# A change to a kernel

A Trainium2 kernel in raw Bass. Each change is traced through the code before it is run; then its result is given, and at the end why.

## The inputs

The reference program's inputs, by name, type and shape:

~~~text
L0_attn_x: float32 [4, 2048, 256]
L0_attn_rkv_w: float32 [1536, 256]
L0_attn_out_w: float32 [256, 512]
L0_attn_time_decay: float32 [256]
L0_attn_time_first: float32 [256]
L0_attn_time_decay_rev: float32 [256]
L0_attn_time_first_rev: float32 [256]
L0_ffn_gate_w: float32 [32, 256]
L0_ffn_gate_b: float32 [32]
L0_ffn_w1: float32 [32, 257, 1024]
L0_ffn_w2: float32 [32, 1025, 256]
L1_attn_wq: float32 [256, 256]
L1_attn_wk: float32 [256, 256]
L1_attn_wv: float32 [256, 256]
L1_ffn_router_prob: float32 [4, 512, 4]
L1_ffn_norm_w: float32 [256]
L1_ffn_norm_b: float32 [256]
L1_ffn_q_w: float32 [256, 256]
L1_ffn_q_b: float32 [256]
L1_ffn_k_w: float32 [256, 256]
L1_ffn_k_b: float32 [256]
L1_ffn_v_w: float32 [256, 256]
L1_ffn_v_b: float32 [256]
L1_ffn_o_w: float32 [256, 256]
L1_ffn_o_b: float32 [256]
~~~

## The kernel

This version passes the check below. Parts that the changes do not touch are left out, as marked.

~~~python
from contextlib import ExitStack
import concourse.bass as bass
from concourse import mybir
F32 = mybir.dt.float32
F32R = mybir.dt.float32r
ALU = mybir.AluOpType
ACT = mybir.ActivationFunctionType
AX_X = mybir.AxisListType.X
P = 128
B, T, D = 4, 2048, 256
TOK = B * T
GT = 512
J = GT // P
NG = TOK // GT
CC = D // P
EPS = 1e-5
def wait(eng, sem, value, step=None):
    if isinstance(value, int):
        if value > 0:
            eng.wait_ge(sem, value)
        return
    eng.wait_ge(sem, value)
    if step is not None:
        eng.sem_inc(step, 1)
# ... lines 25 to 37 left out
    def __init__(self, eng, sem, per_round, step=None):
        self.eng, self.sem, self.per, self.step = eng, sem, per_round, step
# ... lines 40 to 48 left out
    def link(self, ins, apart=False):
# ... lines 50 to 53 left out
class Mem:
    def __init__(self, nc, ctx, tag):
        self.nc, self.ctx, self.tag, self.sems = nc, ctx, tag, []
        ctx.callback(self.clear)
    def clear(self):
        self.nc.clear_and_free_semaphores(self.sems)
        self.nc.all_engine_barrier()
    def sb(self, name, shape, dt=F32):
        return self.ctx.enter_context(self.nc.sbuf_tensor(f"{self.tag}_{name}", shape, dt))
    def ps(self, name, shape, dt=F32):
        return self.ctx.enter_context(self.nc.psum_tensor(f"{self.tag}_{name}", shape, dt))
    def sem(self, name):
        self.sems.append(self.nc.alloc_semaphore(name=f"{self.tag}_{name}"))
        return self.sems[-1]
def group(v, g):
    if isinstance(g, int):
        return v[g]
    n = len(v.shape)
    axes = " ".join("abcdef"[:n - 1])
    return v[bass.ds(g, 1)].rearrange(f"o {axes} -> (o a) {' '.join('abcdef'[1:n - 1])}")
def tokens(ap):
    return ap.rearrange("(g j p) n -> g p j n", j=J, p=P)
# ... lines 76 to 78 left out
        ins = nc.vector.bn_stats(stats[:, j, :], src[:, j, :])
    ch.link(ins, apart=True)
    for j in range(J):
        ins = nc.vector.bn_aggr(mv[:, j, :], stats[:, j, :])
# ... lines 83 to 88 left out
        ins = nc.vector.tensor_scalar(dst[:, j, :], src[:, j, :], mv[:, j, 0:1], rstd[:, j:j + 1],
                                      ALU.subtract, ALU.mult)
# ... lines 91 to 94 left out
        X = [m.sb(f"X{u}", [P, J, D]) for u in range(2)]
        XN = [m.sb(f"XN{u}", [P, J, D]) for u in range(2)]
        XT = [m.sb(f"XT{u}", [P, CC, GT]) for u in range(2)]
# ... lines 98 to 101 left out
        nhalf = m.sb("nhalf", [P, J])
        ident = m.sb("ident", [P, P])
        PT = [m.ps(f"PT{u}", [P, CC, GT]) for u in range(2)]
        loaded = [m.sem(f"loaded{u}") for u in range(2)]
        stored = [m.sem(f"stored{u}") for u in range(2)]
        const_ld, half_set, var_ready, rstd_ready, xn_ready = (m.sem(n) for n in (
            "const_ld", "half_set", "var_ready", "rstd_ready", "xn_ready"))
        turned, evac, dve_chain, pool_chain, dve_step, pool_step = (m.sem(n) for n in (
            "turned", "evac", "dve_chain", "pool_chain", "dve_step", "pool_step"))
        out_v = xnT_d.rearrange("c p (g t) -> g p c t", t=GT)
        block = ctx.enter_context(nc.Block())
        R = NG // 2
        @block.sync
        def _(sp):
            sp.dma_start(ident[:, :], ident_d).then_inc(const_ld, 16)
            def body(i):
                for u in range(2):
                    wait(sp, xn_ready, 2 * i + u - 1)
                    sp.dma_start(X[u][:, :, :], group(x_v, 2 * i + u)).then_inc(loaded[u], 16)
            peeled(sp, R, body)
# ... lines 122 to 174 left out
def phase_attention(nc, tag, H, DH, scale, qk_d, v_d, out_d, ident_d):
    N = B * H
    NBLK = T // P
    W = 512
# ... lines 179 to 182 left out
    VW = 32
# ... lines 184 to 255 left out
        ident = m.sb("ident", [P, P])
# ... lines 257 to 270 left out
        const_ld, preset, ring_put, ring_got, nm_ready, nmr_split, nmr_ready, mrow = (m.sem(n) for n in (
            "const_ld", "preset", "ring_put", "ring_got", "nm_ready", "nmr_split", "nmr_ready", "mrow"))
# ... lines 273 to 280 left out
        block = ctx.enter_context(nc.Block())
# ... lines 282 to 317 left out
            def store(it, s):
                wait(sp, norm_done, it + 1, sp_step)
                if TWO:
                    sp.dma_start(group(out_d, it), O[s % 2][:, :, :]).then_inc(ostored[s % 2], 16)
                    return
                for c in range(NCH):
                    sp.dma_start(group(out_d, it)[:, c * W:(c + 1) * W],
                                 O[s % 2][c * DH:(c + 1) * DH, :]).then_inc(ostored[s % 2], 16)
# ... lines 326 to 591 left out
def phase_wkv(nc, xnT_d, wT_d, decay_d, first_d, ident_d, ycat_d):
    TC = 1024
# ... lines 594 to 601 left out
        XT = [m.sb(f"XT{u}", [P, CC, T]) for u in range(2)]
# ... lines 603 to 606 left out
        ident = m.sb("ident", [P, P])
        PQ = [m.ps(f"PQ{q}", [P, TC]) for q in range(3)]
        NP = m.ps("NP", [P, TC])
        const_ld, w_exp, w_ready, proj, v_got, r_got, mscan, dd, relu, ex = (m.sem(n) for n in (
            "const_ld", "w_exp", "w_ready", "proj", "v_got", "r_got", "mscan", "dd", "relu", "ex"))
# ... lines 612 to 614 left out
        stored, x_ld = ([m.sem(f"{q}{u}") for u in range(2)] for q in ("stored", "x_ld"))
        x_v = xnT_d.rearrange("c p (b t) -> b p c t", t=T)
        y_v = ycat_d.rearrange("q p (b t) -> b q p t", t=T)
        block = ctx.enter_context(nc.Block())
# ... lines 619 to 637 left out
            def load(b):
                sp.dma_start(XT[b % 2][:, :, :], x_v[b]).then_inc(x_ld[b % 2], 16)
            def store(b, n):
                dr, h, c = UNITS[n]
                wait(sp, y_done, NU * b + n + 1)
                sp.dma_start(y_v[b][dr * CC + h, :, span(dr, c):span(dr, c) + TC],
                             Y[n % 2][:, :]).then_inc(stored[n % 2], 16)
# ... lines 645 to 732 left out
        def _(pool):
            for g in range(B * NU):
                s = g % 2
                wait(pool, p_done, g - 1)
                wait(pool, v_got, g + 1)
                wait(pool, carry, 3 * g + 2)
                wait(pool, ex, 4 * g + 2)
                nc.gpsimd.tensor_tensor(EV[s][:, :], E2S[s][:, :], V[s][:, :], ALU.mult).then_inc(pv, 1)
                wait(pool, n_put, g - 1)
                wait(pool, ex, 4 * g + 3)
                nc.gpsimd.tensor_tensor(T2[s][:, :], E2[s][:, :], V[s][:, :], ALU.mult).then_inc(pv, 1)
# ... lines 744 to 829 left out
EXPERTS = 32
HEADS1, DH1 = 16, 16
HEADS2, DH2 = 8, 32
def phase_rows(nc, tag, src_kind, src, x_d, xnew_d, ident_d, post_kind, post, xn_d=None):
    E4 = T // GT
    NL = 3 if post_kind == "sliced" else 2
    H, DH = (HEADS1, DH1) if post_kind == "rope" else (HEADS2, DH2)
    with ExitStack() as ctx:
        m = Mem(nc, ctx, tag)
        X = [m.sb(f"X{u}", [P, J, D]) for u in range(2)]
        XN = [m.sb(f"XN{u}", [P, J, D]) for u in range(2)]
        TMP = m.sb("TMP", [P, J, D])
        XT = [m.sb(f"XT{u}", [P, CC, GT]) for u in range(2)]
        stats, mv, veps, rstd = ([m.sb(f"{q}{k}", [P, J] + e) for k in range(NL)]
                                 for q, e in (("stats", [6]), ("mv", [2]), ("veps", []), ("rstd", [])))
        nhalf = m.sb("nhalf", [P, J])
        ident = m.sb("ident", [P, P])
        PT = m.ps("PT", [P, CC, GT])
        if src_kind != "heads":
            PA = m.ps("PA", [P, J, D])
# ... lines 850 to 862 left out
        else:
            VW = 32
            WQ = m.sb("WQ", [P, CC, 3 * D])
            HI = [m.sb(f"HI{u}", [P, 4, GT], F32R) for u in range(2)]
            LO = [m.sb(f"LO{u}", [P, 4, GT], F32R) for u in range(2)]
            VB = [m.sb(f"VB{u}", [P, H, J, VW]) for u in range(2)]
        if post_kind == "rope":
            ROPE = m.sb("ROPE", [P, T // P, 2, 2, DH // 2])
            RT = [m.sb(f"RT{k}", [P, 2, H, DH // 2]) for k in range(4)]
            QR = [m.sb(f"QR{u}", [P, J, 2, H, DH]) for u in range(2)]
            QF = [m.sb(f"QF{u}", [P, GT]) for u in range(2)]
            QK = [m.ps(f"QK{u}", [P, 2 * D]) for u in range(2)]
            PV = m.ps("PV", [P, 2, D])
            PQ = m.ps("PQ", [P, GT])
        if post_kind == "sliced":
# ... lines 878 to 882 left out
            PV = m.ps("PV", [P, J, D])
# ... lines 884 to 889 left out
        a_ld, x_ld, x_st, n_st, l_st = ([m.sem(f"{n}{u}") for u in range(2)]
# ... lines 891 to 896 left out
        block = ctx.enter_context(nc.Block())
        def a_tile(u, j):
            return PA[:, j, :] if src_kind != "heads" else A[u][:, :, j, :]
        def before(b, e, k=1):
# ... lines 901 to 906 left out
        def _(sp):
# ... lines 908 to 925 left out
            def load(b, e):
# ... lines 927 to 942 left out
            def store(b, e):
                g, u = E4 * b + e, e % 2
                wait(sp, xnew, g + 1, sstep)
                sp.dma_start(group(tokens(xnew_d), g), X[u][:, :, :]).then_inc(x_st[u], 16)
                if xn_d is not None:
                    wait(sp, xn_ready, g + 1, sstep)
                    sp.dma_start(group(tokens(xn_d), g), XN[u][:, :, :]).then_inc(n_st[u], 16)
            def store_post(b, e):
# ... lines 951 to 955 left out
                else:
                    wait(sp, split_done, 4 * g + 4, sstep)
                    qk = group(post[-2].rearrange("a l (b h) d t -> b a l (h d) t", b=B), b)
# ... lines 959 to 983 left out
        def _(pool):
# ... lines 985 to 1002 left out
            def split(b, e, ks):
                g, u = E4 * b + e, e % 2
                for k in ks:
                    if k == 0:
                        wait(pool, l_st[u], stored_by(b, e), pstep)
                    wait(pool, qk_got, 4 * g + k + 1, pstep)
                    nc.gpsimd.tensor_copy(HI[u][:, k, :], QF[k % 2][:, :]).then_inc(hi_done, 1)
                    wait(pool, hi_done, 4 * g + k + 1)
                    nc.gpsimd.tensor_tensor(LO[u][:, k, :], QF[k % 2][:, :], HI[u][:, k, :].bitcast(F32),
                                            ALU.subtract).then_inc(split_done, 1)
# ... lines 1013 to 1027 left out
        def _(pe):
            pe.wait_ge(const_ld, 16 * NCONST)
            def source(b, e):
# ... lines 1031 to 1044 left out
            def turn(b, e):
                g, u = E4 * b + e, e % 2
                S = XI if post_kind == "sliced" else XN
                wait(pe, inner, g + 1)
                wait(pe, xt, g)
                for c in range(CC):
                    for j in range(J):
                        ins = nc.tensor.transpose(PT[:, c, j * P:(j + 1) * P],
                                                  S[u][:, j, c * P:(c + 1) * P], ident[:, :])
                ins.then_inc(turned, 1)
            def project(b, e):
# ... lines 1056 to 1099 left out
            def turn_qk(b, e, k):
                g, u = E4 * b + e, e % 2
                a, c = divmod(k, CC)
                if k == 0:
                    wait(pe, post_done, J * (g + 1), pe_step)
                wait(pe, qk_got, 4 * g + k, pe_step)
                hs = slice(c * (H // CC), (c + 1) * (H // CC))
                for j in range(J):
                    ins = nc.tensor.transpose(PQ[:, j * P:(j + 1) * P], QR[u][:, j, a, hs, :], ident[:, :])
                ins.then_inc(qk_put, 1)
# ... lines 1110 to 1124 left out
        def _(act):
            act.wait_ge(const_ld, 16 * NCONST)
            def copy_turned(b, e):
                g, u = E4 * b + e, e % 2
                wait(act, turned, g + 1)
                if post_kind == "gate":
                    wait(act, proj, g - 1)
                else:
                    wait(act, vproj, V_PARTS * (g - 1))
                nc.scalar.activation(XT[u][:, :, :], PT[:, :, :], ACT.Copy).then_inc(xt, 1)
# ... lines 1135 to 1159 left out
            def take_qk(b, e, k):
                g = E4 * b + e
                wait(act, qk_put, 4 * g + k + 1)
                wait(act, split_done, 4 * g + k - 1)
                nc.scalar.activation(QF[k % 2][:, :], PQ[:, :], ACT.Copy).then_inc(qk_got, 1)
# ... lines 1165 to 1177 left out
        def _(dve):
# ... lines 1179 to 1198 left out
            def post_rope(b, e, js):
                g, u = E4 * b + e, e % 2
                for j in js:
                    blk = J * e + j
                    qk = QK[j % 2][:, :].rearrange("p (a h i r) -> p a h i r", a=2, h=H, r=2)
# ... lines 1204 to 1277 left out
def phase_sliced(nc, ao_d, x_d, xnew_d, xl_d, ident_d, w_d, bias_d, nw_d, nb_d, qk_d, v_d):
    E4 = T // GT
    NGR = B * E4
    H, DH = HEADS2, DH2
    NX = 3
    tag = "r6"
    with ExitStack() as ctx:
        m = Mem(nc, ctx, tag)
        A = [m.sb(f"A{u}", [P, HEADS1, J, DH1]) for u in range(NX)]
        X = [m.sb(f"X{u}", [P, J, D]) for u in range(NX)]
        XS, XN, XI = ([m.sb(f"{q}{u}", [P, J, D]) for u in range(2)] for q in ("XS", "XN", "XI"))
        XT = [m.sb(f"XT{u}", [P, CC, GT]) for u in range(2)]
        ST0, ST1 = (m.sb(q, [P, J, 6]) for q in ("ST0", "ST1"))
        MV0, MV1 = (m.sb(q, [P, J, 2]) for q in ("MV0", "MV1"))
        VE0, RS0 = (m.sb(q, [P, J]) for q in ("VE0", "RS0"))
        VE1 = m.sb("VE1", [P, 2, J])
        RS1 = [m.sb(f"RS1{u}", [P, 2, J]) for u in range(2)]
        NB0, NB1 = ([m.sb(f"{q}{u}", [P, J]) for u in range(2)] for q in ("NB0", "NB1"))
        nhalf = m.sb("nhalf", [P, 2, J])
        ident = m.sb("ident", [P, P])
        WQ, WS = (m.sb(q, [P, CC, 3 * D]) for q in ("WQ", "WS"))
# ... lines 1299 to 1304 left out
        HI = [m.sb(f"HI{u}", [P, 4, GT], F32R) for u in range(2)]
        LO = [m.sb(f"LO{u}", [P, 4, GT], F32R) for u in range(2)]
        VB = [m.sb(f"VB{u}", [P, H, J, DH]) for u in range(2)]
        PT = m.ps("PT", [P, CC, GT])
        PO = [m.ps(f"PO{a}", [P, CC, GT]) for a in range(2)]
        PV = m.ps("PV", [P, J, D])
        const_ld, half_set, stat0, stat1, var0, var1, eps0, eps1, rs0, rs1 = (m.sem(n) for n in (
            "const_ld", "half_set", "stat0", "stat1", "var0", "var1", "eps0", "eps1", "rs0", "rs1"))
        nb0_done, nb1_done, x_sum, xs_done, xn_done, xi_done, turned, xt, proj, vproj = (m.sem(n) for n in (
            "nb0_done", "nb1_done", "x_sum", "xs_done", "xn_done", "xi_done", "turned", "xt", "proj", "vproj"))
        hi_done, lo_done, v_done, nb_wide, w_scaled, b_put, b_done = (m.sem(n) for n in (
            "hi_done", "lo_done", "v_done", "nb_wide", "w_scaled", "b_put", "b_done"))
        a_ld, x_ld = ([m.sem(f"{n}{u}") for u in range(NX)] for n in ("a_ld", "x_ld"))
        xs_st, xn_st, l_st = ([m.sem(f"{n}{u}") for u in range(2)] for n in ("xs_st", "xn_st", "l_st"))
        block = ctx.enter_context(nc.Block())
# ... lines 1320 to 1322 left out
        def _(sp):
            def load(g):
                b, e = divmod(g, E4)
                u = g % NX
                ab = ao_d.rearrange("(b h) p n d -> b p h n d", b=B)[b]
                wait(sp, x_sum, g - NX + 1)
                sp.dma_start(A[u][:, :, :, :], ab[:, :, e * J:(e + 1) * J, :]).then_inc(a_ld[u], 16)
                wait(sp, xi_done, g - NX + 1)
                wait(sp, xs_done, g - NX + 1)
                wait(sp, xn_done, g - NX + 1)
                sp.dma_start(X[u][:, :, :], group(tokens(x_d), g)).then_inc(x_ld[u], 16)
            def store(g):
                u = g % 2
                wait(sp, xs_done, g + 1)
                sp.dma_start(group(tokens(xnew_d), g), XS[u][:, :, :]).then_inc(xs_st[u], 16)
                wait(sp, xn_done, g + 1)
                sp.dma_start(group(tokens(xl_d), g), XN[u][:, :, :]).then_inc(xn_st[u], 16)
            def store_qkv(g):
                b, e = divmod(g, E4)
                u = g % 2
                qk = qk_d.rearrange("a l (b h) d t -> b a l (h d) t", b=B)[b]
# ... lines 1344 to 1373 left out
        def _(pool):
            nc.gpsimd.memset(nhalf[:, :, :], -0.5).then_inc(half_set, 1)
            pool.wait_ge(half_set, 1)
            def scale0(g):
                wait(pool, var0, g + 1)
                nc.gpsimd.tensor_scalar(VE0[:, :], MV0[:, :, 1], EPS, None, ALU.add).then_inc(eps0, 1)
                wait(pool, eps0, g + 1)
                nc.gpsimd.tensor_tensor(RS0[:, :], VE0[:, :], nhalf[:, 0, :], ALU.pow).then_inc(rs0, 1)
            def scale1(g):
                wait(pool, var1, g + 1)
                nc.gpsimd.tensor_scalar(VE1[:, 0, :], MV1[:, :, 1], 1.0 + EPS, EPS * EPS, ALU.mult,
                                        ALU.add).then_inc(eps1, 1)
                nc.gpsimd.tensor_scalar(VE1[:, 1, :], MV1[:, :, 1], EPS, None, ALU.add).then_inc(eps1, 1)
                wait(pool, xn_done, g - 1)
                wait(pool, eps1, 2 * g + 2)
                nc.gpsimd.tensor_tensor(RS1[g % 2][:, :, :], VE1[:, :, :], nhalf[:, :, :], ALU.pow).then_inc(rs1, 1)
# ... lines 1390 to 1395 left out
        def _(pe):
# ... lines 1397 to 1409 left out
            def turn(g):
                wait(pe, xi_done, g + 1)
                wait(pe, xt, g)
                for c in range(CC):
                    for j in range(J):
                        ins = nc.tensor.transpose(PT[:, c, j * P:(j + 1) * P],
                                                  XI[g % 2][:, j, c * P:(c + 1) * P], ident[:, :])
                ins.then_inc(turned, 1)
            def project(g):
# ... lines 1419 to 1442 left out
        def _(act):
# ... lines 1444 to 1460 left out
            def copy_turned(g):
                wait(act, turned, g + 1)
                wait(act, vproj, g - 1)
                nc.scalar.activation(XT[g % 2][:, :, :], PT[:, :, :], ACT.Copy).then_inc(xt, 1)
            def high(g):
                e, u = g % E4, g % 2
                wait(act, l_st[u], 80 * (g // 2))
                for a in range(2):
                    wait(act, proj, 2 * g + a + 1)
                    for c in range(CC):
                        q = a * CC + c
                        nc.scalar.activation(HI[u][:, q, :], PO[a][:, c, :], ACT.Identity,
                                             bias=BCE[:, e, q:q + 1]).then_inc(hi_done, 1)
# ... lines 1474 to 1480 left out
        def _(dve):
            def stats_a(g):
                wait(dve, a_ld[g % NX], 16 * (g // NX + 1))
                for j in range(J):
                    ins = nc.vector.bn_stats(ST0[:, j, :], A[g % NX][:, :, j, :])
                ins.then_inc(stat0, 1)
                wait(dve, stat0, g + 1)
                for j in range(J):
                    ins = nc.vector.bn_aggr(MV0[:, j, :], ST0[:, j, :])
                ins.then_inc(var0, 1)
            def add(g):
                u = g % NX
                wait(dve, rs0, g + 1)
                wait(dve, x_ld[u], 16 * (g // NX + 1))
# ... lines 1495 to 1498 left out
                ins.then_inc(x_sum, 1)
                wait(dve, xs_done, g - 1)
                nc.vector.scalar_tensor_tensor(out=NB0[g % 2][:, :], in0=MV0[:, :, 0], scalar=-1.0, in1=RS0[:, :],
                                               op0=ALU.mult, op1=ALU.mult).then_inc(nb0_done, 1)
            def stats_x(g):
                wait(dve, x_sum, g + 1)
                for j in range(J):
                    ins = nc.vector.bn_stats(ST1[:, j, :], X[g % NX][:, j, :])
                ins.then_inc(stat1, 1)
                wait(dve, stat1, g + 1)
                for j in range(J):
                    ins = nc.vector.bn_aggr(MV1[:, j, :], ST1[:, j, :])
                ins.then_inc(var1, 1)
            def inner(g):
                u = g % 2
                wait(dve, rs1, g + 1)
                wait(dve, turned, g - 1)
                for j in range(J):
                    ins = nc.vector.tensor_scalar(XI[u][:, j, :], X[g % NX][:, j, :], MV1[:, j, 0:1],
                                                  RS1[u][:, 0, j:j + 1], ALU.subtract, ALU.mult)
                ins.then_inc(xi_done, 1)
                wait(dve, xn_done, g - 1)
                nc.vector.scalar_tensor_tensor(out=NB1[u][:, :], in0=MV1[:, :, 0], scalar=-1.0, in1=RS1[u][:, 1, :],
                                               op0=ALU.mult, op1=ALU.mult).then_inc(nb1_done, 1)
            def low(g):
                e, u = g % E4, g % 2
                wait(dve, l_st[u], 80 * (g // 2))
                for q in range(2 * CC):
                    a, c = divmod(q, CC)
                    wait(dve, hi_done, 4 * g + q + 1)
                    nc.vector.scalar_tensor_tensor(out=LO[u][:, q, :], in0=PO[a][:, c, :], scalar=BCE[:, e, q:q + 1],
                                                   in1=HI[u][:, q, :].bitcast(F32), op0=ALU.add,
                                                   op1=ALU.subtract).then_inc(lo_done, 1)
            def values(g):
                e, u = g % E4, g % 2
                wait(dve, vproj, g + 1)
                bv = BVE[:, e, :].rearrange("p (h d) -> p h d", d=DH).unsqueeze(2).to_broadcast([P, H, J, DH])
                nc.vector.tensor_tensor(VB[u][:, :, :, :], PV[:, :, :].rearrange("p j (h d) -> p h j d", d=DH),
                                        bv, ALU.add).then_inc(v_done, 1)
            stats_a(0)
            dve.wait_ge(const_ld, 16 * 6)
            for c in range(CC):
                nc.vector.tensor_copy(NBB[:, c, :], NB[:, c:c + 1].to_broadcast([P, P])).then_inc(nb_wide, 1)
            for c in range(CC):
                nc.vector.tensor_scalar(WS[:, c, :], WQ[:, c, :], NW[:, c:c + 1], None, ALU.mult).then_inc(w_scaled, 1)
            for g in range(NGR):
                add(g)
                stats_x(g)
                if g + 1 < NGR:
                    stats_a(g + 1)
                inner(g)
                if g == 0:
                    dve.wait_ge(b_put, 1)
                    nc.vector.tensor_tensor(BCE[:, :, :],
                                            PO[0][:, 0, 0:E4 * 2 * CC].rearrange("p (e q) -> p e q", q=2 * CC),
                                            BC[:, :].unsqueeze(1).to_broadcast([P, E4, 2 * CC]),
                                            ALU.add).then_inc(b_done, 1)
                    nc.vector.tensor_tensor(BVE[:, :, :], PV[:, :, :],
                                            BV[:, :].unsqueeze(1).to_broadcast([P, E4, D]), ALU.add).then_inc(b_done, 1)
                    dve.wait_ge(b_done, 2)
                else:
                    low(g - 1)
# ... lines 1561 to 1566 stand in the diff
    NE = EXPERTS
    EG = NE // 4
    BE = B * NE
    with ExitStack() as ctx:
        m = Mem(nc, ctx, "moe")
        LG = m.sb("LG", [BE, T])
        TOP = m.sb("TOP", [BE, 8])
        RP = m.sb("RP", [BE, T])
        nmax, total, rtotal = (m.sb(n, [BE, 1]) for n in ("nmax", "total", "rtotal"))
        WTS = m.sb("WTS", [P, NB, BE])
        XB = [m.sb(f"XB{u}", [P, NB, D]) for u in range(2)]
        MTS = m.sb("MTS", [P, CC, NE, B])
        ME = m.sb("ME", [P, CC, 4, B])
        PICK = m.sb("PICK", [NE, NE, B])
        PK = m.sb("PK", [NE, 4, B])
        W1 = [m.sb(f"W1{u}", [P, 4, CC, HID]) for u in range(2)]
        W2 = [m.sb(f"W2{u}", [P, 4, HC, D]) for u in range(2)]
        B1 = m.sb("B1", [NE, HID])
        B2 = m.sb("B2", [NE, D])
        HS = m.sb("HS", [P, HID])
        HT = m.sb("HT", [P, HC, 4, B])
        OS = m.sb("OS", [P, EG, D])
        ident = m.sb("ident", [P, P])
        PH = m.ps("PH", [P, HID])
        TP = m.ps("TP", [P, HC, P])
        PM = m.ps("PM", [P, 512])
        PO = m.ps("PO", [P, 512])
# ... lines 1594 to 1596 left out
        (const_ld, lg_ld, nmax_done, zeroed, exp_done, soft, w_done, w_st, wt_put,
         wt_got, mts_done, me_done, h_put, h_got, t_put, t_got, o_put,
         o_got, o_st, xb_used, sp_step, dve_step, pe_step, act_step) = (m.sem(n) for n in names)
        w1_ld, w2_ld, x_ld = ([m.sem(f"{n}{u}") for u in range(2)] for n in ("w1_ld", "w2_ld", "x_ld"))
# ... lines 1601 to 1603 left out
        block = ctx.enter_context(nc.Block())
        def part(v, eg, k):
# ... lines 1606 to 1609 left out
        def _(sp):
            sp.dma_start(LG[:, :], lg_d.rearrange("b e t -> (b e) t")).then_inc(lg_ld, 16)
            for b in range(2):
                sp.dma_start(XB[b][:, :, :], xb_v[b]).then_inc(x_ld[b], 16)
            for dst, ap in ((ident[:, :], ident_d), (PICK[:, :, :], pick_d), (B1[:, :], w1_d[:, D, :]),
                            (B2[:, :], w2_d[:, HID, :])):
                sp.dma_start(dst, ap).then_inc(const_ld, 16)
            def load(eg, u):
                wait(sp, h_put, eg - 1, sp_step)
                for k in range(4):
                    sp.dma_start(W1[u][:, k, :, :], part(w1_v, eg, k)).then_inc(w1_ld[u], 16)
                wait(sp, o_put, eg - 1, sp_step)
                for k in range(4):
                    sp.dma_start(W2[u][:, k, :, :], part(w2_v, eg, k)).then_inc(w2_ld[u], 16)
            for eg in range(2):
                load(eg, eg)
            for b in range(2, B):
                sp.wait_ge(xb_used, b - 1)
                sp.dma_start(XB[b % 2][:, :, :], xb_v[b]).then_inc(x_ld[b % 2], 16)
            sp.wait_ge(w_done, 1)
            sp.dma_start(w_d.rearrange("b e t -> (b e) t"), LG[:, :]).then_inc(w_st, 16)
# ... lines 1631 to 1640 left out
        def _(dve):
# ... lines 1642 to 1647 left out
            nc.vector.tensor_scalar(LG[:, :], LG[:, :], rtotal[:, 0:1], None, ALU.mult).then_inc(soft, 1)
# ... lines 1649 to 1681 left out
        def _(act):
# ... lines 1683 to 1694 left out
        def _(pe):
# ... lines 1696 to 1743 left out
def phase_out(nc, ao_d, ow_d, ob_d, xl_d, x_d, out_d):
    E4 = T // GT
    with ExitStack() as ctx:
        m = Mem(nc, ctx, "fin")
        AT = [m.sb(f"AT{u}", [P, CC, GT]) for u in range(2)]
        X = [m.sb(f"X{u}", [P, J, D]) for u in range(2)]
# ... lines 1750 to 1755 left out
        nhalf = m.sb("nhalf", [P, J])
        PA = m.ps("PA", [P, J, D])
# ... lines 1758 to 1761 left out
        a_ld, x_ld, z_ld, x_st = ([m.sem(f"{n}{u}") for u in range(2)] for n in ("a_ld", "x_ld", "z_ld", "x_st"))
        block = ctx.enter_context(nc.Block())
# ... lines 1764 to 1766 left out
        def _(sp):
# ... lines 1768 to 1770 left out
            def load(b, e):
                g, u = E4 * b + e, e % 2
                ab = group(ao_d.rearrange("(b c h) d t -> b (h d) c t", b=B, c=CC), b)
                wait(sp, a_done, g - 1, sstep)
                sp.dma_start(AT[u][:, :, :], ab[:, :, e * GT:(e + 1) * GT]).then_inc(a_ld[u], 16)
                wait(sp, xnew, g - 1, sstep)
                sp.dma_start(Z[u][:, :, :], group(tokens(xl_d), g)).then_inc(z_ld[u], 16)
                wait(sp, x_st[u], nth(b, e) - 16, sstep)
                sp.dma_start(X[u][:, :, :], group(tokens(x_d), g)).then_inc(x_ld[u], 16)
# ... lines 1780 to 1783 left out
            for u in range(2):
                sp.wait_ge(x_st[u], 8 * B * E4)
        @block.tensor
        def _(pe):
            pe.wait_ge(const_ld, 32)
            def body(b):
                for e in range(E4):
                    g, u, mm = E4 * b + e, e % 2, D >> e
                    chunks = [(c, min(P, mm - c * P)) for c in range(CC) if mm > c * P]
                    wait(pe, a_ld[u], nth(b, e), pe_step)
# ... lines 1794 to 1798 left out
                    ins.then_inc(a_done, 1)
            peeled(pe, B, body)
        @block.scalar
        def _(act):
# ... lines 1803 to 1807 left out
            def store(g, u):
                wait(act, xnew, g + 1)
                act.dma_start(group(tokens(out_d), g), X[u][:, :, :]).then_inc(x_st[u], 16)
# ... lines 1811 to 1813 left out
        def _(pool):
            nc.gpsimd.memset(nhalf[:, :], -0.5).then_inc(half_set, 1)
            pool.wait_ge(half_set, 1)
            def body(b):
                for e in range(E4):
                    g = E4 * b + e
                    wait(pool, var, g + 1, pstep)
                    nc.gpsimd.tensor_scalar(veps[:, :], mv[:, :, 1], EPS, None, ALU.add).then_inc(pool_chain, 1)
                    wait(pool, pool_chain, g + 1)
                    nc.gpsimd.tensor_tensor(rstd[:, :], veps[:, :], nhalf[:, :], ALU.pow).then_inc(rs, 1)
            peeled(pool, B, body)
        @block.vector
        def _(dve):
            ch = Chain(dve, chain, 3 * E4, step)
            dve.wait_ge(const_ld, 32)
            def body(b):
                ch.start(b)
                for e in range(E4):
                    g, u, mm = E4 * b + e, e % 2, D >> e
                    wait(dve, z_ld[u], nth(b, e))
                    ch.link(nc.vector.tensor_tensor(Z[u][:, :, 0:mm], Z[u][:, :, 0:mm],
                                                    OB[:, 0:mm].unsqueeze(1).to_broadcast([P, J, mm]), ALU.add))
                    wait(dve, a_done, g + 1)
                    nc.vector.tensor_tensor(Z[u][:, :, 0:mm], Z[u][:, :, 0:mm], PA[:, :, 0:mm],
                                            ALU.add).then_inc(summed, 1)
# ... lines 1839 to 1842 left out
                    wait(dve, x_ld[u], nth(b, e))
                    nc.vector.tensor_tensor(X[u][:, :, :], X[u][:, :, :], TMP[:, :, :], ALU.add).then_inc(xnew, 1)
                ch.end()
            peeled(dve, B, body)
def sandwich(nc, d, out_d):
    def dram(name, shape):
        return nc.dram_tensor(name, shape, F32, kind="Internal").ap()
    xnT = dram("xnT", [CC, P, TOK])
    ycat = dram("ycat", [2 * CC, P, TOK])
    x1, xn2, x2, x3, xl = (dram(n, [TOK, D]) for n in ("x1", "xn2", "x2", "x3", "xl"))
    logits, routed = (dram(n, [B, EXPERTS, T]) for n in ("logits", "routed"))
    expert_out = dram("expert_out", [B, EXPERTS, D])
    qk1 = dram("qk1", [2, 2, B * HEADS1, DH1, T])
    v1 = dram("v1", [B * HEADS1, P, T // P, 32])
    ao1 = dram("ao1", [B * HEADS1, P, T // P, DH1])
    qk2 = dram("qk2", [2, 2, B * HEADS2, DH2, T])
    v2 = dram("v2", [B * HEADS2, P, T // P, 32])
    ao2 = dram("ao2", [B * HEADS2, DH2, T])
    ident = d["ident"]
    phase_norm_x(nc, tokens(d["x"]), ident, xnT)
    phase_wkv(nc, xnT, d["rkv_w"], d["decay"], d["first"], ident, ycat)
# ... lines 1864 to 1871 stand in the diff
def kernel(**inputs):
    import numpy as _np
    import concourse.bacc as _bacc
    from concourse.bass_utils import run_bass_kernel_spmd as _run
    a = {k: _np.asarray(v) for k, v in inputs.items()}
    def columns(name):
        return _np.stack([a[name], a[name + "_rev"]]).reshape(2 * CC, P).T
    def selector(dh):
        width = 32 if dh + 1 <= 32 else 64
        return (_np.arange(P)[:, None] % width == _np.arange(dh + 1)[None, :]).astype(_np.float32)
    freq = (1.0 / 10000.0 ** (_np.arange(0, DH1, 2, dtype=_np.float32) / DH1)).astype(_np.float32)
    angle = _np.outer(_np.arange(T, dtype=_np.float32), freq)
    rope = _np.stack([_np.cos(angle), _np.sin(angle)], 1)
    rope = _np.stack([rope * DH1 ** -0.5, rope], 2).reshape(T // P, P, 2, 2, DH1 // 2)
    arrays = {
        "x": a["L0_attn_x"].reshape(TOK, D),
        "rkv_w": a["L0_attn_rkv_w"].T,
        "decay": columns("L0_attn_time_decay"),
        "first": columns("L0_attn_time_first"),
        "out_w": a["L0_attn_out_w"].T,
        "gate_w": a["L0_ffn_gate_w"].T,
        "gate_b": a["L0_ffn_gate_b"].reshape(EXPERTS, 1),
        "w1": a["L0_ffn_w1"],
        "w2": a["L0_ffn_w2"],
        "wqkv1": _np.concatenate([a["L1_attn_wq"].T, a["L1_attn_wk"].T, a["L1_attn_wv"].T], 1),
        "wqkv2": _np.concatenate([a["L1_ffn_q_w"].T, a["L1_ffn_k_w"].T, a["L1_ffn_v_w"].T], 1),
# ... lines 1898 to 1900 left out
        "o_w": a["L1_ffn_o_w"].T,
        "o_b": a["L1_ffn_o_b"],
        "ident": _np.eye(P, dtype=_np.float32),
        "pick": _np.repeat(_np.eye(EXPERTS, dtype=_np.float32)[:, :, None], B, axis=2),
        "rope": rope.transpose(1, 0, 2, 3, 4).astype(_np.float32),
        "sel1": selector(DH1),
# ... lines 1907 to 1913 left out
    out_d = nc.dram_tensor("out_0", (TOK, D), F32, kind="ExternalOutput").ap()
    sandwich(nc, views, out_d)
    result = _run(nc, [feed], core_ids=[0]).results[0]["out_0"]
    return result.reshape(B, T, D)
~~~

## The check

Each version is built for the chip and then run in the instruction-level simulator with its race detector on. The run must end, and the outputs must be finite and agree with the reference within bounds. A version can fail by a data race, a semaphore race, a deadlock, NaN or inf, wrong values, a read of memory that it has not written, or a refusal by the build. The simulator fills memory that was never written with NaN and refuses most reads of bytes that still belong to an earlier tile. The race detector takes semaphore waits and drains, with what follows from them, as order. Queue order serves between TensorE's matmuls and transposes, except in the row-tile case below; on another engine it does not order a compute instruction's write after an earlier compute instruction's read, whatever the distance. It also counts as data races, when nothing orders them, two engines on one PSUM bank and 32-partition quadrant, reads included; two matmuls from different row tiles of one tiling mode into one bank and quadrant; and two Pool instructions in which different Q7 cores both read or both write the same 16 partitions, the cores being counted from each operand's start partition. A wait on an engine's compute instruction covers its earlier compute instructions. Most reads of SBUF or PSUM bytes last written under another tensor's name are refused, padding included.

## Change 1, to the kernel above

~~~diff
--- before.py
+++ after.py
@@ -1561,6 +1561,337 @@
                     values(g - 1)
             low(NGR - 1)
             values(NGR - 1)
+def phase_rope(nc, routed_d, eo_d, x_d, xnew_d, ident_d, w_d, rope_d, qk_d, v_d):
+    E4 = T // GT
+    NGR = B * E4
+    H, DH = HEADS1, DH1
+    VW = 32
+    NX = 3
+    NBK = T // P
+    tag = "r4"
+    with ExitStack() as ctx:
+        m = Mem(nc, ctx, tag)
+        A = [m.sb(f"A{u}", [EXPERTS, GT]) for u in range(NX)]
+        X = [m.sb(f"X{u}", [P, J, D]) for u in range(NX)]
+        XT = [m.sb(f"XT{u}", [P, CC, GT]) for u in range(2)]
+        O, OC = (m.sb(q, [EXPERTS, B, D]) for q in ("O", "OC"))
+        OST = m.sb("OST", [EXPERTS, B, 6])
+        OMV = m.sb("OMV", [EXPERTS, B, 2])
+        ST0, ST1 = (m.sb(q, [P, J, 6]) for q in ("ST0", "ST1"))
+        MV0, MV1 = (m.sb(q, [P, J, 2]) for q in ("MV0", "MV1"))
+        VE0, VE1, RS0 = (m.sb(q, [P, J]) for q in ("VE0", "VE1", "RS0"))
+        RS1 = [m.sb(f"RS1{u}", [P, J]) for u in range(2)]
+        nhalf = m.sb("nhalf", [P, J])
+        ident = m.sb("ident", [P, P])
+        MEAN = m.sb("MEAN", [P, P])
+        WQ, WC = (m.sb(q, [P, CC, 3 * D]) for q in ("WQ", "WC"))
+        ROPE = m.sb("ROPE", [P, NBK, 2, 2, DH // 2])
+        COS, SIN = (m.sb(q, [P, NBK, DH // 2, 2]) for q in ("COS", "SIN"))
+        TS = [m.sb(f"TS{u}", [P, 2 * D]) for u in range(2)]
+        QR = [m.sb(f"QR{u}", [P, J, 2 * D]) for u in range(2)]
+        QF = [m.sb(f"QF{u}", [P, GT]) for u in range(2)]
+        HI = [m.sb(f"HI{u}", [P, 4, GT], F32R) for u in range(2)]
+        LO = [m.sb(f"LO{u}", [P, 4, GT], F32R) for u in range(2)]
+        VB = [m.sb(f"VB{u}", [P, H, J, VW]) for u in range(2)]
+        PA = m.ps("PA", [P, J, D])
+        PT = m.ps("PT", [P, CC, GT])
+        QK = [m.ps(f"QK{u}", [P, 2 * D]) for u in range(2)]
+        PV = m.ps("PV", [P, 2, D])
+        PQ = m.ps("PQ", [P, GT])
+        const_ld, w_ld, o_ld, half_set, mean_set, vb_set, o_stat, o_var, o_cent, w_mean, w_cent, tables = (
+            m.sem(n) for n in ("const_ld", "w_ld", "o_ld", "half_set", "mean_set", "vb_set", "o_stat", "o_var",
+                               "o_cent", "w_mean", "w_cent", "tables"))
+        a_done, stat0, stat1, var0, var1, eps0, eps1, rs0, rs1, x_sum, turned, xt, half_turned = (m.sem(n) for n in (
+            "a_done", "stat0", "stat1", "var0", "var1", "eps0", "eps1", "rs0", "rs1", "x_sum", "turned", "xt",
+            "half_turned"))
+        proj, vproj, crossed, direct, roped, v_done, qk_put, qk_got, hi_done, split_done = (m.sem(n) for n in (
+            "proj", "vproj", "crossed", "direct", "roped", "v_done", "qk_put", "qk_got", "hi_done", "split_done"))
+        a_ld, x_ld, x_st = ([m.sem(f"{n}{u}") for u in range(NX)] for n in ("a_ld", "x_ld", "x_st"))
+        l_st = [m.sem(f"l_st{u}") for u in range(2)]
+        block = ctx.enter_context(nc.Block())
+        @block.sync
+        def _(sp):
+            def load(g):
+                b, e = divmod(g, E4)
+                u = g % NX
+                wait(sp, a_done, g - NX + 1)
+                sp.dma_start(A[u][:, :], routed_d[b][:, e * GT:(e + 1) * GT]).then_inc(a_ld[u], 16)
+                wait(sp, turned, g - NX + 1)
+                wait(sp, stat1, g - NX + 1)
+                wait(sp, x_st[u], 16 * (g // NX))
+                sp.dma_start(X[u][:, :, :], group(tokens(x_d), g)).then_inc(x_ld[u], 16)
+            def store(g):
+                wait(sp, x_sum, g + 1)
+                sp.dma_start(group(tokens(xnew_d), g), X[g % NX][:, :, :]).then_inc(x_st[g % NX], 16)
+            def store_qkv(g):
+                b, e = divmod(g, E4)
+                u = g % 2
+                wait(sp, v_done, 2 * g + 2)
+                out = v_d.rearrange("(b h) p n w -> b p h n w", b=B)[b]
+                sp.dma_start(out[:, :, e * J:(e + 1) * J, :], VB[u][:, :, :, :]).then_inc(l_st[u], 16)
+                qk = qk_d.rearrange("a l (b h) d t -> b a l (h d) t", b=B)[b]
+                for a in range(2):
+                    wait(sp, split_done, 4 * g + 2 * a + 2)
+                    for part, tile in enumerate((HI, LO)):
+                        out = qk[a, part].rearrange("(c p) t -> p c t", p=P)
+                        sp.dma_start(out[:, :, e * GT:(e + 1) * GT],
+                                     tile[u][:, 2 * a:2 * a + 2, :].bitcast(F32)).then_inc(l_st[u], 16)
+            sp.dma_start(O[:, :, :], eo_d.rearrange("b e d -> e b d")).then_inc(o_ld, 16)
+            load(0)
+            sp.dma_start(WQ[:, :, :], w_d.rearrange("(c p) n -> p c n", p=P)).then_inc(w_ld, 16)
+            sp.dma_start(ident[:, :], ident_d).then_inc(const_ld, 16)
+            sp.dma_start(ROPE[:, :, :, :, :], rope_d).then_inc(const_ld, 16)
+            load(1)
+            for g in range(NGR):
+                if g + 2 < NGR:
+                    load(g + 2)
+                store(g)
+                if g > 1:
+                    store_qkv(g - 2)
+            store_qkv(NGR - 2)
+            store_qkv(NGR - 1)
+            for u in range(NX):
+                sp.wait_ge(x_st[u], 16 * len(range(u, NGR, NX)))
+            for u in range(2):
+                sp.wait_ge(l_st[u], 40 * NGR)
+        @block.gpsimd
+        def _(pool):
+            nc.gpsimd.memset(nhalf[:, :], -0.5).then_inc(half_set, 1)
+            nc.gpsimd.memset(MEAN[:, :], 1.0 / D).then_inc(mean_set, 1)
+            for u in range(2):
+                ins = nc.gpsimd.memset(VB[u][:, :, :, :], 0.0)
+            ins.then_inc(vb_set, 1)
+            pool.wait_ge(vb_set, 1)
+            for u in range(2):
+                ins = nc.gpsimd.memset(VB[u][:, :, :, DH:DH + 1], 1.0)
+            ins.then_inc(vb_set, 1)
+            pool.wait_ge(half_set, 1)
+            def scale0(g):
+                wait(pool, var0, g + 1)
+                nc.gpsimd.tensor_scalar(VE0[:, :], MV0[:, :, 1], EPS, None, ALU.add).then_inc(eps0, 1)
+                wait(pool, eps0, g + 1)
+                nc.gpsimd.tensor_tensor(RS0[:, :], VE0[:, :], nhalf[:, :], ALU.pow).then_inc(rs0, 1)
+            def scale1(g):
+                wait(pool, var1, g + 1)
+                nc.gpsimd.tensor_scalar(VE1[:, :], MV1[:, :, 1], EPS, None, ALU.add).then_inc(eps1, 1)
+                wait(pool, roped, J * (g - 1))
+                wait(pool, v_done, 2 * (g - 1))
+                wait(pool, eps1, g + 1)
+                nc.gpsimd.tensor_tensor(RS1[g % 2][:, :], VE1[:, :], nhalf[:, :], ALU.pow).then_inc(rs1, 1)
+            def split(g, k):
+                u = g % 2
+                if k == 0:
+                    wait(pool, l_st[u], 80 * (g // 2))
+                wait(pool, qk_got, 4 * g + k + 1)
+                nc.gpsimd.tensor_copy(HI[u][:, k, :], QF[k % 2][:, :]).then_inc(hi_done, 1)
+                wait(pool, hi_done, 4 * g + k + 1)
+                nc.gpsimd.tensor_tensor(LO[u][:, k, :], QF[k % 2][:, :], HI[u][:, k, :].bitcast(F32),
+                                        ALU.subtract).then_inc(split_done, 1)
+            scale0(0)
+            scale1(0)
+            for g in range(NGR):
+                if g + 1 < NGR:
+                    scale0(g + 1)
+                if g > 0:
+                    split(g - 1, 0)
+                    split(g - 1, 1)
+                if g + 1 < NGR:
+                    scale1(g + 1)
+                if g > 0:
+                    split(g - 1, 2)
+                    split(g - 1, 3)
+            for k in range(4):
+                split(NGR - 1, k)
+        @block.tensor
+        def _(pe):
+            def source(g):
+                u = g % NX
+                wait(pe, a_ld[u], 16 * (g // NX + 1))
+                wait(pe, x_sum, g)
+                for j in range(J):
+                    ins = nc.tensor.matmul(PA[:, j, :], A[u][:, j * P:(j + 1) * P], OC[:, g // E4, :],
+                                           start=True, stop=True)
+                ins.then_inc(a_done, 1)
+            def turn(g):
+                wait(pe, x_sum, g + 1)
+                for c in range(CC):
+                    wait(pe, xt, CC * (g - 1) + c + 1)
+                    for j in range(J):
+                        ins = nc.tensor.transpose(PT[:, c, j * P:(j + 1) * P],
+                                                  X[g % NX][:, j, c * P:(c + 1) * P], ident[:, :])
+                    if c < CC - 1:
+                        ins.then_inc(half_turned, 1)
+                ins.then_inc(turned, 1)
+            def project(g, j):
+                u = g % 2
+                wait(pe, xt, CC * (g + 1))
+                wait(pe, roped, J * g + j - 1)
+                for c in range(CC):
+                    ins = nc.tensor.matmul(QK[j % 2][:, :], XT[u][:, c, j * P:(j + 1) * P], WC[:, c, 0:2 * D],
+                                           start=(c == 0), stop=(c == CC - 1))
+                ins.then_inc(proj, 1)
+            def project_v(g, q):
+                u = g % 2
+                wait(pe, v_done, 2 * g + q)
+                for jj in range(2):
+                    j = 2 * q + jj
+                    for c in range(CC):
+                        ins = nc.tensor.matmul(PV[:, jj, :], XT[u][:, c, j * P:(j + 1) * P], WC[:, c, 2 * D:3 * D],
+                                               start=(c == 0), stop=(c == CC - 1))
+                ins.then_inc(vproj, 1)
+            def turn_qk(g, k):
+                u = g % 2
+                if k == 0:
+                    wait(pe, roped, J * (g + 1))
+                wait(pe, qk_got, 4 * g + k)
+                for j in range(J):
+                    ins = nc.tensor.transpose(PQ[:, j * P:(j + 1) * P], QR[u][:, j, k * P:(k + 1) * P], ident[:, :])
+                ins.then_inc(qk_put, 1)
+            pe.wait_ge(o_cent, 1)
+            source(0)
+            pe.wait_ge(mean_set, 1)
+            pe.wait_ge(w_ld, 16)
+            for c in range(CC):
+                nc.tensor.matmul(QK[0][:, :], MEAN[:, :], WQ[:, c, 0:2 * D], start=(c == 0), stop=(c == CC - 1))
+            for c in range(CC):
+                ins = nc.tensor.matmul(PV[:, 0, :], MEAN[:, :], WQ[:, c, 2 * D:3 * D],
+                                       start=(c == 0), stop=(c == CC - 1))
+            ins.then_inc(w_mean, 1)
+            pe.wait_ge(const_ld, 32)
+            for g in range(NGR):
+                turn(g)
+                if g > 0:
+                    turn_qk(g - 1, 0)
+                if g + 1 < NGR:
+                    source(g + 1)
+                if g == 0:
+                    pe.wait_ge(w_cent, 2 * CC)
+                for j in range(J):
+                    project(g, j)
+                    if j % 2:
+                        project_v(g, j // 2)
+                    if g > 0 and j < J - 1:
+                        turn_qk(g - 1, j + 1)
+            for k in range(4):
+                turn_qk(NGR - 1, k)
+        @block.scalar
+        def _(act):
+            def copy_turned(g):
+                for c in range(CC):
+                    if c < CC - 1:
+                        wait(act, half_turned, g + 1)
+                    else:
+                        wait(act, turned, g + 1)
+                    wait(act, vproj, 2 * (g - 1))
+                    nc.scalar.activation(XT[g % 2][:, c, :], PT[:, c, :], ACT.Copy).then_inc(xt, 1)
+            def take_qk(g, k):
+                wait(act, qk_put, 4 * g + k + 1)
+                wait(act, split_done, 4 * g + k - 1)
+                nc.scalar.activation(QF[k % 2][:, :], PQ[:, :], ACT.Copy).then_inc(qk_got, 1)
+            def values(g, q):
+                u = g % 2
+                wait(act, vproj, 2 * g + q + 1)
+                wait(act, rs1, g + 1)
+                wait(act, l_st[u], 80 * (g // 2))
+                for jj in range(2):
+                    j = 2 * q + jj
+                    ins = nc.scalar.activation(VB[u][:, :, j, 0:DH], PV[:, jj, :].rearrange("p (h d) -> p h d", d=DH),
+                                               ACT.Identity, scale=RS1[u][:, j:j + 1])
+                ins.then_inc(v_done, 1)
+            act.wait_ge(vb_set, 2)
+            for g in range(NGR):
+                copy_turned(g)
+                if g > 0:
+                    take_qk(g - 1, 0)
+                    take_qk(g - 1, 1)
+                values(g, 0)
+                if g > 0:
+                    take_qk(g - 1, 2)
+                    take_qk(g - 1, 3)
+                values(g, 1)
+            for k in range(4):
+                take_qk(NGR - 1, k)
+        @block.vector
+        def _(dve):
+            def stats_a(g):
+                wait(dve, a_done, g + 1)
+                for j in range(J):
+                    ins = nc.vector.bn_stats(ST0[:, j, :], PA[:, j, :])
+                ins.then_inc(stat0, 1)
+                wait(dve, stat0, g + 1)
+                for j in range(J):
+                    ins = nc.vector.bn_aggr(MV0[:, j, :], ST0[:, j, :])
+                ins.then_inc(var0, 1)
+            def add(g):
+                u = g % NX
+                wait(dve, rs0, g + 1)
+                wait(dve, x_ld[u], 16 * (g // NX + 1))
+                for j in range(J):
+                    ins = nc.vector.scalar_tensor_tensor(out=X[u][:, j, :], in0=PA[:, j, :], scalar=RS0[:, j:j + 1],
+                                                         in1=X[u][:, j, :], op0=ALU.mult, op1=ALU.add)
+                ins.then_inc(x_sum, 1)
+            def stats_x(g):
+                wait(dve, x_sum, g + 1)
+                for j in range(J):
+                    ins = nc.vector.bn_stats(ST1[:, j, :], X[g % NX][:, j, :])
+                ins.then_inc(stat1, 1)
+                wait(dve, stat1, g + 1)
+                for j in range(J):
+                    ins = nc.vector.bn_aggr(MV1[:, j, :], ST1[:, j, :])
+                ins.then_inc(var1, 1)
+            def rope(g, j):
+                u, blk, n = g % 2, J * (g % E4) + j, J * g + j
+                heads = [t[:, :].rearrange("p (h i r) -> p h i r", i=DH // 2, r=2) for t in (QK[j % 2], TS[j % 2])]
+                qk, ts = heads
+                cos, sin = (t[:, blk, :, :].unsqueeze(1).to_broadcast([P, 2 * H, DH // 2, 2]) for t in (COS, SIN))
+                wait(dve, proj, n + 1)
+                wait(dve, rs1, g + 1)
+                nc.vector.scalar_tensor_tensor(out=ts, in0=qk[:, :, :, ::-1], scalar=RS1[u][:, j:j + 1], in1=sin,
+                                               op0=ALU.mult, op1=ALU.mult).then_inc(crossed, 1)
+                wait(dve, crossed, n + 1)
+                nc.vector.scalar_tensor_tensor(out=qk, in0=qk, scalar=RS1[u][:, j:j + 1], in1=cos,
+                                               op0=ALU.mult, op1=ALU.mult).then_inc(direct, 1)
+                if j == 0:
+                    wait(dve, qk_put, 4 * (g - 1))
+                wait(dve, direct, n + 1)
+                nc.vector.tensor_tensor(QR[u][:, j, :], QK[j % 2][:, :], TS[j % 2][:, :], ALU.add).then_inc(roped, 1)
+            dve.wait_ge(o_ld, 16)
+            for b in range(B):
+                ins = nc.vector.bn_stats(OST[:, b, :], O[:, b, :])
+            ins.then_inc(o_stat, 1)
+            dve.wait_ge(o_stat, 1)
+            for b in range(B):
+                ins = nc.vector.bn_aggr(OMV[:, b, :], OST[:, b, :])
+            ins.then_inc(o_var, 1)
+            dve.wait_ge(o_var, 1)
+            for b in range(B):
+                ins = nc.vector.tensor_scalar(OC[:, b, :], O[:, b, :], OMV[:, b, 0:1], None, ALU.subtract)
+            ins.then_inc(o_cent, 1)
+            stats_a(0)
+            add(0)
+            stats_x(0)
+            dve.wait_ge(w_mean, 1)
+            for c in range(CC):
+                nc.vector.tensor_tensor(WC[:, c, 0:2 * D], WQ[:, c, 0:2 * D], QK[0][:, :],
+                                        ALU.subtract).then_inc(w_cent, 1)
+                nc.vector.tensor_tensor(WC[:, c, 2 * D:3 * D], WQ[:, c, 2 * D:3 * D], PV[:, 0, :],
+                                        ALU.subtract).then_inc(w_cent, 1)
+            dve.wait_ge(const_ld, 32)
+            for r in range(2):
+                nc.vector.tensor_copy(COS[:, :, :, r], ROPE[:, :, 0, 1, :]).then_inc(tables, 1)
+                nc.vector.tensor_scalar(SIN[:, :, :, r], ROPE[:, :, 1, 1, :], 2.0 * r - 1.0, None,
+                                        ALU.mult).then_inc(tables, 1)
+            dve.wait_ge(tables, 4)
+            for g in range(NGR):
+                if g + 1 < NGR:
+                    stats_a(g + 1)
+                rope(g, 0)
+                rope(g, 1)
+                if g + 1 < NGR:
+                    add(g + 1)
+                    stats_x(g + 1)
+                rope(g, 2)
+                rope(g, 3)
 def phase_experts(nc, lg_d, xn_d, w1_d, w2_d, pick_d, ident_d, w_d, o_d):
     HID = 1024
     NB, HC = T // P, HID // P
@@ -1864,8 +2195,8 @@
     phase_rows(nc, "r2", "scan", (ycat, d["out_w"]), d["x"], x1, ident,
                "gate", (d["gate_w"], d["gate_b"], logits), xn_d=xn2)
     phase_experts(nc, logits, xn2, d["w1"], d["w2"], d["pick"], ident, routed, expert_out)
-    phase_rows(nc, "r4", "experts", (routed, expert_out), x1, x2, ident, "rope", (d["wqkv1"], d["rope"], qk1, v1))
-    phase_attention(nc, "at1", HEADS1, DH1, 1.0, qk1, v1, ao1, ident)
+    phase_rope(nc, routed, expert_out, x1, x2, ident, d["wqkv1"], d["rope"], qk1, v1)
+    phase_attention(nc, "at1", HEADS1, DH1, DH1 ** -0.5, qk1, v1, ao1, ident)
     phase_sliced(nc, ao1, x2, x3, xl, ident, d["wqkv2"], d["bias2"], d["norm_w"], d["norm_b"], qk2, v2)
     phase_attention(nc, "at2", HEADS2, DH2, D ** -0.5, qk2, v2, ao2, ident)
     phase_out(nc, ao2, d["o_w"], d["o_b"], xl, x3, out_d)
~~~

### Trace

**Step 1. The diff, hunk by hunk.**
- Hunk 1 adds `phase_rope`.
  - SBUF: A, X (3 slots each); XT, TS, QR, QF, HI, LO, VB, RS1 (2 slots each); O, OC, OST, OMV, nhalf, ident, MEAN, WQ, WC, ROPE, COS, SIN and small statistics tiles.
  - PSUM: PA, PT, QK0/1, PV, PQ.
  - 46 semaphores, and streams for all five engines.
- Hunk 2 calls `phase_rope` in place of `phase_rows("r4")`. The first attention's scale becomes `DH1 ** -0.5` instead of 1.0.

**Step 2. Space.** PSUM: PA is 4·256·4 = 4 KiB, 2 banks; PT 2; QK 1+1; PV 1; PQ 1. That makes 8 of 8. SBUF is about 124 KiB per partition (QR, HI, LO and VB are 16 KiB each; X and WQ+WC 12 KiB each), well under 208 KiB.

**Step 3. Is the algebra the same?** MEAN is 1/256, and the matmuls over both c give each column's mean of W in every partition. WC = W − mean, so x@WC equals (x − mean(x))@W, and RS1 is applied afterwards. OC has zero row mean, so PA has zero mean over D and `add` needs only RS0. `rope` is [P,16,cos/sin,q/k,8], and index 1 is the unscaled copy. SIN is −sin at r=0 and +sin at r=1. With `qk[..., ::-1]`, r=0 gives q0·cos − q1·sin and r=1 gives q1·cos + q0·sin. The removed 0.25 on q returns as the attention scale; the second attention already passes a scale other than 1. The attention body is left out.

**Step 4. Start-up.** DVE waits o_ld 16, then o_stat and o_var, and raises o_cent. PE waits o_cent and runs source(0) (a_ld[0]=16). DVE stats_a(0) leads to Pool scale0(0), then add(0), stats_x(0). PE writes the weight means into QK[0] and PV[:,0] after mean_set and w_ld. w_mean sits on the last one and covers both. WC raises w_cent to 4, and project(0,0) is behind `pe.wait_ge(w_cent, 2 * CC)`, so neither bank is rewritten under DVE's reads. COS/SIN are complete at tables=4. ACT starts after vb_set=2; the ones memset is behind vb_set=1.

**Step 5. PA and first statistics.** source(g+1) waits `x_sum` g+1, so add(g) has read PA. Does stats_a(g+1) overwrite ST0 under bn_aggr(g)? It waits a_done g+2, which follows x_sum g+1, raised after that bn_aggr. MV0: Pool's read precedes rs0 g+1, awaited in add(g). RS0: scale0(g+1) waits var0 g+2, raised after add(g). VE0 closes along the same path.

**Step 6. ST1, MV1, RS1.** stats_x(g+1) waits x_sum g+2, raised by DVE's own later add, so bn_aggr(g) is done. MV1 is read by scale1(g), and rope(g,0) waits rs1 g+1 before stats_x(g+1). RS1 slot g%2 was read by rope(g−2) and values(g−2); scale1(g) waits roped 4(g−1) and v_done 2(g−1), exactly those.

**Step 7. X slots.** load(3) waits a_done 1, turned 1, stat1 1 and x_st[0] 16: source, turn, bn_stats and store of group 0. At g=15: a_done 13, turned 13, stat1 13, x_st[0] 80, store of group 12. Final waits use 6, 5 and 5 stores. Each slot has one load in flight, so its waits are unambiguous.

**Step 8. PT and XT.** Each PT[:,c,:] is a full bank. turn(g) waits xt 2(g−1)+c+1, copy c of g−1. ACT reads bank 0 after half_turned g+1 while PE fills bank 1. XT[g%2] is rewritten after vproj 2(g−1), the last read of group g−2; at g=2 that is 2.

**Step 9. QK, TS, QR.** With n=4g+j, project waits roped n−1, covering rope n−2, the last user of that bank. TS[j%2] was read by add n−2; could the crossed product overwrite it on queue order alone? DVE waits proj n+1, and PE raised it after roped n−1, so it is ordered. The in-place QK write follows `crossed` n+1; the sum follows `direct` n+1. QR[u] waits qk_put 4(g−1), all reads of g−2.

**Step 10. PV, PQ, QF.** project_v waits v_done 2g+q, every earlier PV read. Its two accumulation groups in one bank run one after the other, so the second's clearing of bits does not hurt the finished first. PQ waits qk_got 4g+k. QF[k%2] waits split_done 4g+k−1, split k−2 done.

**Step 11. HI, LO, VB and l_st.** Five DMAs per group give 80. Group 2 waits 80 on slot 0, all of group 0. Can the VB store of group g add to l_st before Pool's wait at 80·(g//2)? It follows v_done 2g+2, and ACT already saw the full 80·(g//2), so the older increments alone meet Pool's wait. The end is 8·80 = 640 = 40·16. VB's zero padding is ordered before the DMA through vb_set and v_done.

**Step 12. Circular waits, middle trip g=5.** PE: turn(5) needs x_sum 6; turn_qk(4,0) needs roped 20 and qk_got 16; source(6); project(5,0). DVE: stats_a(6) needs source(6), which needs no rope of group 5. ACT: take(4,0), take(4,1) need qk_put 18, issued after project(5,0). values(5,0) needs vproj 11 and rs1 6, from Pool's trip 4. take(4,2), take(4,3) need split_done 17 and 18, which Pool issues before scale1(6). Pool's scale1(6) needs var1 7, after rope(5,1), whose project(5,1) needs only qk_got 17 ahead of it. take(4,3) needs project(5,2), needing roped 21, rope(5,0). SP at store(5) has already issued store_qkv(2), so no slot starves. No cycle appears. After the last trip Pool, PE and ACT each do four k for group 15.

**Step 13. Operand legality.** Each DVE instruction has at most one PSUM tensor, the PSUM output is fp32, and Pool touches SBUF only. Source matmuls use K=32 from partition 0, so one row tile writes PA. The broadcasts are on inputs. The reversed slice has step −1 over two elements inside the bank. The Trainium skill's perf-mode page counts step ±1 among unit steps, so a negative step is expressible; how the builder slices it is not shown. `values` scales by a [P,1] pointer on ScalarE, which that engine takes.

**Step 14. Weighing.** No printed line leaves an unordered access or a cycle. The riskiest new access is the in-place rotation in QK with TS reused, closed by `wait(dve, crossed, n + 1)` and by `wait(pe, roped, J * g + j - 1)` through proj. Residual risk is the reversed slice at build and the unseen attention code's use of scale. The forecast is a pass.

Verdict before the run: it passes the check (chance of passing: 82 in 100).

### Result

The version passed the check. It also gave the right result on a Trainium2 chip.

## Why change 1 passed

A near version failed with a data race:

~~~text
RaceCondition: Single-core race (core 0)
WRITE(r4_X0) without proper synchronization with prior op READ(r4_X0) which is DVE instruction #1105, but this WRITE is only synchronized with DVE instructions through #1102. The current op is SDMA packets on HWDGE queue of SP (qSPDynamicHW) engines 0,1,2,3,4,5,6,7,8,9,10,11,12,13,14,15 (#231 on engine 0).
Prior Instruction I-7445 : DVE BNStats out=[dt.float32@r4_ST1_set+12:[[24, 128], [1, 6]]] in=[dt.float32@r4_X0_set+512:[[1024, 128], [1, 256]]] 
[cut]
~~~

From that version to this one:

~~~diff
--- before.py
+++ after.py
@@ -1618,4 +1618,5 @@
                 sp.dma_start(A[u][:, :], routed_d[b][:, e * GT:(e + 1) * GT]).then_inc(a_ld[u], 16)
                 wait(sp, turned, g - NX + 1)
+                wait(sp, stat1, g - NX + 1)
                 wait(sp, x_st[u], 16 * (g // NX))
                 sp.dma_start(X[u][:, :, :], group(tokens(x_d), g)).then_inc(x_ld[u], 16)
@@ -1848,9 +1849,9 @@
                 nc.vector.scalar_tensor_tensor(out=ts, in0=qk[:, :, :, ::-1], scalar=RS1[u][:, j:j + 1], in1=sin,
                                                op0=ALU.mult, op1=ALU.mult).then_inc(crossed, 1)
+                wait(dve, crossed, n + 1)
                 nc.vector.scalar_tensor_tensor(out=qk, in0=qk, scalar=RS1[u][:, j:j + 1], in1=cos,
                                                op0=ALU.mult, op1=ALU.mult).then_inc(direct, 1)
                 if j == 0:
                     wait(dve, qk_put, 4 * (g - 1))
-                wait(dve, crossed, n + 1)
                 wait(dve, direct, n + 1)
                 nc.vector.tensor_tensor(QR[u][:, j, :], QK[j % 2][:, :], TS[j % 2][:, :], ALU.add).then_inc(roped, 1)
~~~

The easiest place to break is reuse of an `X` slot. After `add(g)`, two engines and a DMA read `X[g % NX]`: DVE in `stats_x`, PE in `turn`, and the store. `load` must be ordered after all three. It waits `turned` for PE, `x_st[u]` for the store and `stat1` for `bn_stats`.

The near version lacked `wait(sp, stat1, g - NX + 1)`. Both remaining waits reach DVE only through `x_sum`, since `turn` and `store` each wait `x_sum` g+1. That covers DVE up to the last `add`, likely #1102. The blamed #1105 reads `r4_X0` at +512 and writes `r4_ST1` at +12, which is block j=2 of `stats_x`, the third instruction after #1102. The later load overwrote bytes nothing showed as read.

With `stat1`, load(3) waits for value 1, raised by the last `bn_stats` of group 0, and that covers the three before it. The deciding rule is the check's: order comes from semaphore waits and drains, with what follows from them, and a wait on an engine's compute instruction covers its earlier compute instructions. The message confirms it. The trace's other risk, the in-place QK write, is held by `wait(dve, crossed, n + 1)` in the printed code; the message says nothing of it.

The trace in hindsight. The forecast was right. Step 7 decided it: load(3) needs a_done 1, turned 1, stat1 1 and x_st[0] 16, and load(15) needs 13, 13, 13 and 80. Recounting gives the same.

Step 13 is false in "at most one PSUM tensor": `out=qk, in0=qk` names two PSUM operands; the true fact is at most one PSUM input. Step 12 is false in "needs only qk_got 17 ahead of it": `project(5,1)` also waits xt 12 and roped 20, both already met on PE. Its "so no slot starves" does not follow from store_qkv(2) alone: `values(5, 0)` waits l_st[1] 160, which needs store_qkv(3), and SP issues that after store(5) in the same trip, on waits that nothing of group 5's ropes or values holds back.

Step 3 and step 14 leaned on the left-out attention body for the scale. The pass settles that, and the reversed slice at build; the chip's right result covers both there.

To carry over. When a change gives a rotating buffer a DMA reload, list every reader of the old contents and find a wait that follows each one's last read; a wait that reaches an engine only through an earlier instruction, as `turned` and `x_st` do through `x_sum`, does not cover that engine's later reads.
